# A change to a kernel

A Trainium2 kernel in Tile for eight cores. Each change is traced through the code before it is run; then its result is given, and at the end why.

## The inputs

From the reference program:

~~~python
kernel_name = 'mk_audio_tower_d1_tok_aud1d512_c5a754'
~~~

The reference program's inputs, by name, type and shape, before any split over the cores:

~~~text
x: bfloat16 [64, 80000]
L0_attn_Wk: bfloat16 [512, 32]
L0_attn_bk: bfloat16 [32]
L0_attn_Wq: bfloat16 [512, 32]
L0_attn_bq: bfloat16 [32]
L0_attn_Wv: bfloat16 [512, 512]
L0_attn_bv: bfloat16 [512]
L0_attn_set_weights: bfloat16 [4]
L0_attn_pos_freqs: bfloat16 [8]
L0_attn_Wg: bfloat16 [512, 512]
L0_attn_bg: bfloat16 [512]
L0_attn_pos_weight: bfloat16 [1]
L0_attn_Wo: bfloat16 [512, 512]
L0_attn_bo: bfloat16 [512]
L0_ffn_Wg: bfloat16 [512, 16]
L0_ffn_bg: bfloat16 [16]
L0_ffn_We: bfloat16 [16, 512, 512]
L0_ffn_be: bfloat16 [16, 512]
~~~

## The kernel

This version passes the check below. Parts that the changes do not touch are left out, as marked.

~~~python
import numpy as np
import ml_dtypes
import concourse.bass as bass
from concourse import mybir
from concourse.libnrt import PhysicalAddress, logical_to_physical_core_id, get_dma_mask_from_physical
BF = mybir.dt.bfloat16
F32 = mybir.dt.float32
U32 = mybir.dt.uint32
ACT = mybir.ActivationFunctionType
ALU = mybir.AluOpType
ENG = mybir.EngineType
PI = 3.1415925
NTOK = 157
PADT = 160
EPS = 1e-5
def input_shard_spec():
    return {"x": (("core_a", "core_b", "hbm"), None)}
def _consts():
# ... lines 19 to 29 left out
    c["dt"] = np.stack([D[0::2, :256].T, D[1::2, :256].T]).astype(np.float32).astype(bf)
    M = np.concatenate([0.5 * (Dc[:, :256] + Dc[:, 511:255:-1]), 0.5 * (Dc[:, :256] - Dc[:, 511:255:-1])], 1)
    c["dc"] = np.ascontiguousarray(M.reshape(4, 128, 4, 8, 16).transpose(3, 1, 0, 2, 4).reshape(8, 128, 256)).astype(np.float32).astype(bf)
    tp = np.arange(128)[:, None]
    tt = np.arange(PADT)[None, :]
    main = (tp <= tt).astype(np.float32)
    p = np.arange(128)
    bd = np.zeros((128, 4, 32), np.float32)
    for q in range(128):
        bd[q, q // 32, q % 32:] = 1.0
    valid = np.zeros((128, 4), np.float32)
    for q in range(128):
        if q % 32 < NTOK - 128:
            valid[q, q // 32] = 1.0
    c["cb"] = np.concatenate([np.eye(128), main, bd.reshape(128, 128), valid, np.ones((128, 1)), np.zeros((128, 3))], 1).astype(np.float32).astype(bf)
    f = np.zeros((128, 16 + 320 + 16), np.float32)
    cosrow = (p % 64) < 32
    f[:, 0] = np.where(cosrow, -1.0, 1.0)
    f[:, 1] = np.where(cosrow, -PI / 2, 0.0)
    f[:, 2] = np.where((p % 16) < 8, 0.25, 0.0)
    sidx = (p % 32) // 8
    for q in range(128):
        f[q, 3 + sidx[q]] = 1.0
        f[q, 7 + q // 32] = 1.0
    f[:, 11] = -0.5
    f[:, 12] = 0.5
    f[:, 16:176] = np.arange(PADT)[None, :]
    f[:, 176:336] = 1.0 / np.sqrt((np.arange(PADT)[None, :] + 1.0) * 8.0)
    f[:, 336:352] = np.arange(16)[None, :]
    c["cf"] = f
    c["dbar"] = dbar.astype(np.float32)[None, :].astype(bf)
    return c
def kernel(tc, ins, outs):
    nc = tc.nc
    out = outs[0]
    x = ins["x"]
    P = {k[3:]: v for k, v in ins.items() if k.startswith("L0_")}
    C = {k: nc.inline_tensor(v, name="c_" + k) for k, v in _consts().items()}
    V, S, G, T = nc.vector, nc.scalar, nc.gpsimd, nc.tensor
# ... lines 69 to 75 stand in the diff
            return psp.tile([128, 512], F32, name=name, tag="P", bufs=5)
        def pst():
# ... lines 78 to 84 stand in the diff
            e.dma_start(out=xg[g][:, 0:4, :], in_=x[4 * g:4 * g + 4, 0:65536].rearrange("b (p f) -> p b f", f=512))
            for j in range(4):
                e2.dma_start(out=xg[g][32 * j:32 * j + 28, 4, :],
                             in_=x[4 * g + j, 65536:156 * 512].rearrange("(p f) -> p f", f=512))
            e2.dma_start(out=xg[g][28:128:32, 4, 0:128], in_=x[4 * g:4 * g + 4, 156 * 512:80000])
        cb = cst.tile([128, 424], BF, name="cb")
        cf = cst.tile([128, 352], F32, name="cf")
# ... lines 92 to 104 stand in the diff
        nc.sync.dma_start(out=dc[:].rearrange("p k m -> p (k m)"), in_=C["dc"][bass.ds(pid, 1), :, :].rearrange("e p m -> p (e m)"))
        nc.sync.dma_start(out=wkq[:, :, 0:32], in_=wr(P["attn_Wk"]))
# ... lines 107 to 134 stand in the diff
        maskm = cb[:, 128:288]
        maskbd = cb[:, 288:416]
        validt = cb[:, 416:420]
        ones = cb[:, 420:421]
        def exp_neg(dst, z, shape, nm):
            th = wrk.tile(shape, F32, name=nm + "th")
            S.activation(th[:], z, ACT.Tanh, scale=0.5)
            dn = wrk.tile(shape, F32, name=nm + "dn")
            V.tensor_scalar(dn[:], th[:], -1.0, 1.0, ALU.mult, ALU.add)
            V.reciprocal(dn[:], dn[:])
            V.scalar_tensor_tensor(dst, th[:], 1.0, dn[:], ALU.add, ALU.mult)
        bkq = cst.tile([128, 1], F32, name="bkq")
        bg2 = cst.tile([128, 4], F32, name="bg2")
        swf = cst.tile([128, 4], F32, name="swf")
        swm = cst.tile([128, 1], F32, name="swm")
        swe = cst.tile([128, 4], F32, name="swe")
        sws = cst.tile([128, 1], F32, name="sws")
        wsel = cst.tile([128, 1], F32, name="wsel")
        wsj = cst.tile([128, 4], F32, name="wsj")
        wn = cst.tile([128, 160], BF, name="wn")
        cs = cst.tile([128, 1], F32, name="cs")
        csh = cst.tile([128, 1], F32, name="csh")
        def prep0():
            V.tensor_copy(bkq[:], bcol[:, 0:1])
            V.tensor_scalar(bg2[:], bgc[:], 0.5, None, ALU.mult)
            V.tensor_copy(swf[:], sw[:])
            V.reduce_max(swm[:], swf[:], axis=mybir.AxisListType.X)
            V.tensor_scalar(swf[:], swf[:], swm[:], None, ALU.subtract)
            exp_neg(swe[:], swf[:], [128, 4], "sw")
            V.reduce_sum(sws[:], swe[:], axis=mybir.AxisListType.X)
            V.reciprocal(sws[:], sws[:])
            V.tensor_tensor(wsj[:], swe[:], cf[:, 3:7], ALU.mult)
            V.reduce_sum(wsel[:], wsj[:], axis=mybir.AxisListType.X)
            V.tensor_scalar(wsel[:], wsel[:], sws[:], 0.5, ALU.mult, ALU.mult)
            V.tensor_scalar(wn[:], cf[:, 176:336], wsel[:], None, ALU.mult)
# ... lines 170 to 177 stand in the diff
        fg = fgt[:, :, :]
        def fw():
            pk_ = ps("pfk")
            for k in range(4):
                T.matmul(pk_[0:64, 0:64], lhsT=dc[:, k, :], rhs=wkq[:, k, :], start=(k == 0), stop=(k == 3))
            V.tensor_copy(fsl[:, 0:128].rearrange("p (a b n) -> p a b n", a=2, b=2),
                          pk_[0:64, 0:64].rearrange("p (a n) -> p a n", a=2)[:, :, None, :].to_broadcast([64, 2, 2, 32]))
            for n, w in ((128, wv), (640, wg)):
                pp = ps("pf")
# ... lines 187 to 202 stand in the diff
        atl = [cst.tile([128, 2, 4, 32], BF, name=f"atl{g}") for g in range(2)]
        def prep():
            frf = cst.tile([128, 1], F32, name="frf")
            V.tensor_copy(frf[64:80, :], fr[64:80, :])
            pf = cst.tile([128, 160], F32, name="pf")
            pr = cst.tile([128, 160], F32, name="pr")
            h = slice(64, 80)
            V.tensor_scalar(pf[h, :], cf[h, 16:176], frf[h, :], cf[h, 2:3], ALU.mult, ALU.add)
            V.tensor_scalar(pr[h, :], pf[h, :], 12582912.0, None, ALU.add)
            V.tensor_scalar(pr[h, :], pr[h, :], 12582912.0, None, ALU.subtract)
            V.tensor_tensor(pf[h, :], pf[h, :], pr[h, :], ALU.subtract)
            pk = cst.tile([128, 160], BF, name="pk")
            S.activation(pk[h, :], pf[h, :], ACT.Sin, scale=2 * PI)
            pq = cst.tile([128, 160], BF, name="pq")
            V.scalar_tensor_tensor(pq[h, :], pk[h, :], cs[h, :], cf[h, 176:336], ALU.mult, ALU.mult)
            pqn = cst.tile([128, 160], BF, name="pqn")
            V.scalar_tensor_tensor(pqn[h, :], pk[h, :], csh[h, :], cf[h, 176:336], ALU.mult, ALU.mult)
            for g in range(2):
                V.tensor_copy(kT[g][h, :, :], pk[h, None, :].to_broadcast([16, 4, 160]))
                V.tensor_copy(qT[g][h, :, :], pqn[h, None, :].to_broadcast([16, 4, 160]))
            pa = ps("pa")
            T.matmul(pa[:, 0:160], lhsT=pk[h, 0:128], rhs=pq[h, :], start=True, stop=True)
            pb = ps("pb")
            pkt = cst.tile([128, 4, 32], BF, name="pkt")
            V.tensor_copy(pkt[h, :, :], pk[h, None, 128:160].to_broadcast([16, 4, 32]))
            T.matmul(pb[:, 0:128], lhsT=pkt[h, :, :].rearrange("p a b -> p (a b)"),
                     rhs=pq[h, None, 128:160].to_broadcast([16, 4, 32]), start=True, stop=True)
            for g in range(2):
                G.tensor_copy(amat[1][:, 4, :], amat[0][:, 4, :]) if g else V.tensor_tensor(amat[g][:, 4, :], pa[:, 0:160], maskm, ALU.mult)
                G.tensor_copy(atl[1][:, 1, :, :], atl[0][:, 1, :, :]) if g else V.tensor_tensor(atl[g][:, 1, :, :].rearrange("p a b -> p (a b)"), pb[:, 0:128], maskbd, ALU.mult)
# ... lines 233 to 240 stand in the diff
        idx = two([128, 4, 8], "idx", U32)
# ... lines 242 to 262 stand in the diff
            V.tensor_tensor(var, mu, mu, ALU.mult)
            V.scalar_tensor_tensor(var, ssq, 1.0 / 512, var, ALU.mult, ALU.subtract)
            V.tensor_scalar(var, var, EPS, None, ALU.add)
# ... lines 266 to 272 stand in the diff
            S.activation(j1[:], xg[g][:, i, :], ACT.Square, accum_out=ssq1[g][:, i:i + 1])
        def mean1(g, i):
            j2 = wrk.tile([128, 512], BF, name="junkv", bufs=1)
            V.scalar_tensor_tensor(j2[:], xg[g][:, i, :], 1.0, dbar[:], ALU.mult, ALU.mult, accum_out=mu1[g][:, i:i + 1])
        def fold(E, g, i, m):
            E.tensor_tensor(uvs[g][:, i, 256 * m:256 * m + 256], xg[g][:, i, 0:256], xg[g][:, i, 511:255:-1],
                            ALU.subtract if m else ALU.add)
        def r1calc(g):
            var = wrk.tile([128, 5], F32, name="var1")
            rstd(var[:], ssq1[g][:], mu1[g][:], r1[g][:], 5)
            return var
        def s1calc(g, var):
            V.tensor_tensor(s1[g][:], var[:], r1[g][:], ALU.mult)
# ... lines 286 to 292 stand in the diff
            for c in range(4):
                T.transpose(pt[:, c, :], xss[g, i][:, 128 * c:128 * c + 128], ident)
            f = S.copy if E is S else E.tensor_copy
            if i < 4:
                f(xT[g][:, :, i, 0:128], pt[:])
            else:
                f(xTt[g][:], pt[:])
        def trt(g):
            G.tensor_copy(xT[g][:, :, :, 128:160], xTt[g][:].rearrange("p c (j t) -> p c j t", j=4))
        def kq(g, u):
            pk_ = ps("pkq")
            o = pk_[:, 0:320]
            for c in range(4):
                T.matmul(o, lhsT=fkq[:, c, :], rhs=xT[g][:, c, 2 * u:2 * u + 2, :], start=(c == 0), stop=(c == 3))
            t = wrk.tile([128, 320], F32, name="tkq")
            S.activation(t[:], o, ACT.Tanh, bias=bkq[:])
            V.scalar_tensor_tensor(t[:], t[:], cf[:, 0:1], t[:], ALU.mult, ALU.max)
            S.activation(kT[g][0:64, 2 * u:2 * u + 2, :], t[0:64, :].rearrange("p (b t) -> p b t", b=2), ACT.Sin,
                         scale=PI, bias=cf[0:64, 1:2])
            q = wrk.tile([128, 2, 160], BF, name="qraw")
            S.activation(q[64:128, :, :], t[64:128, :].rearrange("p (b t) -> p b t", b=2), ACT.Sin,
                         scale=PI, bias=cf[64:128, 1:2])
            V.tensor_tensor(qT[g][0:64, 2 * u:2 * u + 2, :], q[64:128, :, :],
                            wn[64:128, None, :].to_broadcast([64, 2, 160]), ALU.mult)
        def vval(g, i):
            if vv[g] is None:
                alloc(vv, g, "vv")
            pp = ps("pv")
            for c in range(4):
                T.matmul(pp[:], lhsT=tok(xT[g], xTt[g], c, i), rhs=fv[:, c, :], start=(c == 0), stop=(c == 3))
            V.tensor_tensor(vv[g][:, i, :], pp[:], bv[:], ALU.add)
        def gt(g, u, d):
            if th[g] is None:
                alloc(th, g, "th", (128, 4, 4, 160))
            pp = ps("pg")
            for c in range(4):
                T.matmul(pp[:, 0:320], lhsT=fg[:, c, 128 * d:128 * d + 128], rhs=xT[g][:, c, 2 * u:2 * u + 2, :],
                         start=(c == 0), stop=(c == 3))
            S.activation(th[g][:, d, 2 * u:2 * u + 2, :], pp[:, 0:320].rearrange("p (b t) -> p b t", b=2), ACT.Tanh,
                         scale=0.5, bias=bg2[:, d:d + 1])
        def am(g, u):
            pp = ps("pA")
            for b in range(2):
                T.matmul(pp[:, 160 * b:160 * b + 160], lhsT=kT[g][0:80, 2 * u + b, 0:128], rhs=qT[g][0:80, 2 * u + b, :],
                         start=(b == 0), stop=(b == 1), skip_group_check=True)
            V.tensor_tensor(amat[g][:, 2 * u:2 * u + 2, :], pp[:, 0:320].rearrange("p (b t) -> p b t", b=2),
                            maskm[:, None, :].to_broadcast([128, 2, 160]), ALU.mult)
        def amt(g):
            pp = ps("pAt")
            G.tensor_copy(kTt[g][0:80, :, :], kT[g][0:80, :, 128:160])
            T.matmul(pp[:, 0:128], lhsT=kTt[g][0:80, :, :].rearrange("p a b -> p (a b)"), rhs=qT[g][0:80, :, 128:160], start=True, stop=True)
            V.tensor_tensor(atl[g][:, 0, :, :].rearrange("p a b -> p (a b)"), pp[:, 0:128], maskbd, ALU.mult)
        def hs(g, i):
            if base[g] is None:
                alloc(base, g, "base")
            pp = ps("ph")
            for e in range(2):
# ... lines 350 to 356 stand in the diff
        bss = {}
        def hsb(g, i):
            G.tensor_tensor(base[g][:, i, :], bss[g, i][:], bo[:], ALU.add)
        def av(g, u, d):
            if tg[g] is None:
                alloc(tg, g, "tg", (128, 4, 4, 160))
            pp = pst2()
            dsl = slice(128 * d, 128 * d + 128)
            for b in range(2):
                j = 2 * u + b
                T.matmul(pp[:, b, 0:320], lhsT=vv[g][:, j, dsl], rhs=amat[g][:, j:5:4 - j, :], start=True, stop=False,
                         skip_group_check=True)
                T.matmul(pp[:, b, 0:320].rearrange("p (s t) -> p s t", s=2)[:, :, 128:160],
                         lhsT=vv[g][:, 4, dsl], rhs=atl[g][:, :, j, :], start=False, stop=True, skip_group_check=True)
            tm = wrk.tile([128, 2, 160], F32, name="tm")
            V.scalar_tensor_tensor(tm[:], th[g][:, d, 2 * u:2 * u + 2, :], 1.0, pp[:, :, 0:160], ALU.add, ALU.mult)
            V.tensor_tensor(tg[g][:, d, 2 * u:2 * u + 2, :], tm[:], pp[:, :, 160:320], ALU.add)
            G.tensor_copy(tgt[g][:, d, 64 * u:64 * u + 64].rearrange("p (j t) -> p j t", j=2), tg[g][:, d, 2 * u:2 * u + 2, 128:160])
        def rows(g, u):
            return slice(0, 128) if g == 0 else slice(64 * u, 64 * u + 64)
# ... lines 377 to 382 stand in the diff
                k = (1, 2, 4, 5)[i]
                for d in range(4):
                    T.matmul(pp[:], lhsT=tg[g][:, d, i, 0:128], rhs=wo[:, d, :], start=(d == 0), stop=(d == 3))
            else:
                q = rows(g, u)
                k = 3 * u
                for d in range(4):
# ... lines 390 to 424 stand in the diff
            V.tensor_copy(mh[:], pm[:, 0:8])
            V.tensor_tensor(ml[:], pm[:, 0:8], mh[:], ALU.subtract)
            pl = ps("pl")
            n = 0
            for j in range(2):
                for m in (mh, ml):
                    for c in range(4):
                        T.matmul(pl[:, 16 * j:16 * j + 16], lhsT=m[:, 2 * c + j:2 * c + j + 1].to_broadcast([128, 128]),
# ... lines 433 to 439 stand in the diff
                V.max(mx[:, j, :], lg[:, j, :])
                V.max_index(idx[g][:, j0 + j, :], mx[:, j, :], lg[:, j, :])
                iv = nc.sync.value_load(idx[g][0:1, j0 + j, 0:1], min_val=0, max_val=15)
# ... lines 443 to 467 stand in the diff
            pp = ps("py")
# ... lines 469 to 488 stand in the diff
                r = arm.logical % 8
                root = arm.logical - r
                rootp = logical_to_physical_core_id(root, arm.node_id_4, trn_type="TRN2")
                pa_ = PhysicalAddress.from_phys(rootp, node_id=arm.node_id_4)
                m = get_dma_mask_from_physical(arm.pa.phys, rootp)
                if r:
                    for g, i, u in lst:
                        q = slice(0, 128) if i < 4 else rows(g, u)
                        cc.remote_dma(land[g, i, u][q, r - 1, :], ot[g][q, i, :], remote_sem=cc.sems[lst0.index((g, i, u))], pid=pa_.pnc,
                                      routing_id=pa_.rid, dma_engine_mask=m)
                else:
                    tot = 0
                    for k in range(1, 8):
                        ph = logical_to_physical_core_id(root + k, arm.node_id_4, trn_type="TRN2")
                        tot += bin(get_dma_mask_from_physical(ph, rootp)).count("1")
                    cc.wait_entry_barrier(synchronizes=[land[ch][:] for ch in lst0])
                    for g, i, u in lst:
                        js = range(4) if g == 0 else range(2 * u, 2 * u + 2)
                        if i < 4:
                            nc.sync.dma_start(out=ov[4 * g + i, 0:128, 0, :], in_=ot[g][:, i, :])
                        else:
                            for j in js:
                                nc.sync.dma_start(out=ov[4 * g + j, 128:NTOK, 0, :], in_=ot[g][32 * j:32 * j + NTOK - 128, 4, :])
                        cc.wait_inc(cc.sems[lst0.index((g, i, u))], tot, acquire=[land[g, i, u][:]])
                        if i < 4:
                            nc.sync.dma_start(out=ov[4 * g + i, 0:128, 1:8, :], in_=land[g, i, u][:])
                        else:
                            for j in js:
                                nc.sync.dma_start(out=ov[4 * g + j, 128:NTOK, 1:8, :], in_=land[g, i, u][32 * j:32 * j + NTOK - 128, :, :])
        CH = [(0, 0, 0), (0, 1, 0), (0, 2, 0), (0, 3, 0), (0, 4, 1), (1, 0, 0), (1, 1, 0), (1, 4, 0), (1, 2, 0), (1, 3, 0), (1, 4, 1)]
        def inter(*lists):
            items = []
            for k, l in enumerate(lists):
                for n, f in enumerate(l):
                    items.append(((n + 0.5) / len(l), k, f))
            for _, _, f in sorted(items, key=lambda t: t[:2]):
# ... lines 525 to 625 stand in the diff
~~~

## The check

Each version is built for the chip and then run in the instruction-level simulator with its race detector on. The run must end, and the outputs must be finite and agree with the reference within bounds. A version can fail by a data race, a semaphore race, a deadlock, NaN or inf, wrong values, a read of memory that it has not written, or a refusal by the build. The simulator fills memory that was never written with NaN and refuses most reads of bytes that still belong to an earlier tile. Tile gives a tile its slot at its first write; tiles of one tag take their slots in the order in which the code first writes them, while other ready work may be reordered; a deadlock over slots is found when the kernel is built.

## Change 1, to the kernel above

~~~diff
--- before.py
+++ after.py
@@ -69,7 +69,7 @@
     We = P["ffn_We"]
     with tc.sbuf_pool(name="cst", bufs=1) as cst, \
          tc.sbuf_pool(name="wrk", bufs=2) as wrk, \
-         tc.sbuf_pool(name="wep", bufs=6) as wep, \
+         tc.sbuf_pool(name="wep", bufs=5) as wep, \
          tc.psum_pool(name="ps", bufs=1) as psp:
         S.preload_act_table_set("silu_and_others")
         def ps(name="ps"):
@@ -78,7 +78,7 @@
             return psp.tile([128, 4, 128], BF, name="pst", tag="A", bufs=1)
         def pst2():
             return psp.tile([128, 2, 512], F32, name="pst2", tag="T", bufs=1)
-        xg = [cst.tile([128, 5, 512], BF, name=f"xg{g}", tag="L", bufs=8) for g in range(2)]
+        xg = [cst.tile([128, 5, 512], BF, name=f"xg{g}", tag="L", bufs=10) for g in range(2)]
         for g in range(2):
             V.memset(xg[g][:, 4, :], 0.0)
         def load_x(g, e, e2):
@@ -92,13 +92,13 @@
         dbar = cst.tile([128, 512], BF, name="dbarb")
         dc = cst.tile([128, 4, 64], BF, name="dcs")
         dt = cst.tile([128, 4, 256], BF, name="dts")
-        wv = cst.tile([128, 4, 512], BF, name="wv", tag="L", bufs=8)
-        wg = cst.tile([128, 4, 512], BF, name="wg", tag="L", bufs=8)
+        wv = cst.tile([128, 4, 512], BF, name="wv", tag="L", bufs=10)
+        wg = cst.tile([128, 4, 512], BF, name="wg", tag="L", bufs=10)
         wo = cst.tile([128, 4, 512], BF, name="wo")
         wkq = cst.tile([128, 4, 64], BF, name="wkq")
         wr = lambda w: w.rearrange("(c p) d -> p c d", p=128)
         S.dma_start(out=dbar[:], in_=C["dbar"][0:1, :].to_broadcast([128, 512]))
-        load_x(0, nc.sync, S)
+        load_x(0, nc.sync, G)
         nc.sync.dma_start(out=wv[:], in_=wr(P["attn_Wv"]))
         nc.sync.dma_start(out=wg[:], in_=wr(P["attn_Wg"]))
         pid = nc.sync.partition_id()
@@ -107,28 +107,29 @@
         nc.sync.dma_start(out=wkq[:, :, 32:64], in_=wr(P["attn_Wq"]))
         nc.sync.dma_start(out=cf[:], in_=C["cf"][:, :])
         nc.sync.dma_start(out=cb[:], in_=C["cb"][:, :])
-        load_x(1, nc.sync, nc.sync)
         nc.sync.dma_start(out=dt[:], in_=C["dt"].rearrange("e (c p) k -> p (e c) k", p=128))
         def bcast(name, vec, n):
             t = cst.tile([128, n], BF, name=name)
-            G.dma_start(out=t[:], in_=vec[None, :].to_broadcast([128, n]))
+            nc.sync.dma_start(out=t[:], in_=vec[None, :].to_broadcast([128, n]))
             return t
+        bo = bcast("bo", P["attn_bo"], 512)
+        load_x(1, nc.sync, nc.sync)
         bcol = cst.tile([128, 4], BF, name="bcol")
         for i, b in enumerate(("bk", "bk", "bq", "bq")):
-            G.dma_start(out=bcol[32 * i:32 * i + 32, 0:1], in_=P["attn_" + b][:, None])
+            S.dma_start(out=bcol[32 * i:32 * i + 32, 0:1], in_=P["attn_" + b][:, None])
         bgc = cst.tile([128, 4], BF, name="bgc")
         with nc.allow_non_contiguous_dma(reason="small bias"):
-            G.dma_start(out=bgc[:], in_=P["attn_bg"].rearrange("(c p) -> p c", p=128))
+            nc.sync.dma_start(out=bgc[:], in_=P["attn_bg"].rearrange("(c p) -> p c", p=128))
         fr = cst.tile([128, 1], BF, name="fr")
         for o in (64, 72):
-            G.dma_start(out=fr[o:o + 8, :], in_=P["attn_pos_freqs"][:, None])
+            nc.sync.dma_start(out=fr[o:o + 8, :], in_=P["attn_pos_freqs"][:, None])
         bv = bcast("bv", P["attn_bv"], 512)
-        bo = bcast("bo", P["attn_bo"], 512)
         sw = bcast("sw", P["attn_set_weights"], 4)
         pw = bcast("pw", P["attn_pos_weight"], 1)
         fbg = bcast("fbg", P["ffn_bg"], 16)
         fwg = cst.tile([128, 4, 16], BF, name="fwg")
         nc.sync.dma_start(out=fwg[:], in_=wr(P["ffn_Wg"]))
+        nc.sync.dma_start(out=wo[:], in_=wr(P["attn_Wo"]))
         bea = cst.tile([16, 512], BF, name="bea")
         nc.sync.dma_start(out=bea[:], in_=P["ffn_be"][:, :])
         ident = cb[:, 0:128]
@@ -170,8 +171,8 @@
             S.activation(cs[:], pw[:], ACT.Tanh, scale=0.5)
             V.tensor_scalar(cs[:], cs[:], 0.5, 0.5, ALU.mult, ALU.add)
             V.tensor_scalar(csh[:], cs[:], -0.5, None, ALU.mult)
-        fkv = cst.tile([128, 4, 640], BF, name="fkv")
-        fgt = cst.tile([128, 4, 512], BF, name="fgt")
+        fkv = cst.tile([128, 4, 640], BF, name="fkv", tag="g5", bufs=12)
+        fgt = cst.tile([128, 4, 512], BF, name="fgt", tag="g5", bufs=12)
         fsl = cst.tile([64, 1152], BF, name="fsl")
         fkq = fkv[:, :, 0:128]
         fv = fkv[:, :, 128:640]
@@ -187,16 +188,12 @@
                 for k in range(4):
                     T.matmul(pp[0:64, :], lhsT=dc[:, k, :], rhs=w[:, k, :], start=(k == 0), stop=(k == 3))
                 S.copy(fsl[:, n:n + 512], pp[0:64, :])
-        def bcast_f():
-            parts = ((fkv, fsl[:, 0:640]), (fgt, fsl[:, 640:1152]))
-            with tc.collective(replica_groups=[list(range(8))], shared_outs=[f[:] for f, _ in parts], sems=2, alternate_barrier_sems=True) as cc:
-                for n, (dst, src) in enumerate(parts):
-                    cc.remote_dma_broadcast_einops(dst[:], src, remote_sem=cc.sems[n], repeat="R (c p) f -> S (R p) c f", sizes={"c": 4})
-                for n, (dst, src) in enumerate(parts):
-                    cc.wait_inc(cc.sems[n], 16, acquire=[dst[:]])
-        def late_loads():
-            V.tensor_copy(wo[0:1, 0, 0:1], fkv[0:1, 0, 0:1])
-            nc.sync.dma_start(out=wo[:], in_=wr(P["attn_Wo"]))
+        parts = ((fkv, fsl[:, 0:640]), (fgt, fsl[:, 640:1152]))
+        def bcast_f(cc):
+            for n, (dst, src) in enumerate(parts):
+                cc.remote_dma_broadcast_einops(dst[:], src, remote_sem=cc.sems[n], repeat="R (c p) f -> S (R p) c f", sizes={"c": 4})
+            for n, (dst, src) in enumerate(parts):
+                cc.wait_inc(cc.sems[n], 16, acquire=[dst[:]])
         kT = [cst.tile([128, 4, 160], BF, name=f"kT{g}") for g in range(2)]
         qT = [cst.tile([128, 4, 160], BF, name=f"qT{g}") for g in range(2)]
         amat = [cst.tile([128, 5, 160], BF, name=f"amat{g}") for g in range(2)]
@@ -233,8 +230,8 @@
         def two(shape, nm, dtype=BF):
             return [cst.tile(shape, dtype, name=f"{nm}{g}") for g in range(2)]
         def big(nm, n=5):
-            return [cst.tile([128, n, 512], BF, name=f"{nm}{g}", tag="g5", bufs=11) for g in range(2)]
-        xT = two([128, 4, 4, 160], "xT")
+            return [cst.tile([128, n, 512], BF, name=f"{nm}{g}", tag="g5", bufs=12) for g in range(2)]
+        xT = [cst.tile([128, 4, 4, 160], BF, name="xT0", tag="L", bufs=10), cst.tile([128, 4, 4, 160], BF, name="xT1")]
         xTt = two([128, 4, 128], "xTt")
         tgt = two([128, 4, 128], "tgt")
         kTt = two([128, 4, 32], "kTt")
@@ -242,21 +239,27 @@
         gate = two([128, 4], "gate", F32)
         gatet = two([128, 2], "gatet", F32)
         r1, s1, nm1, ssq1, mu1 = (two([128, 5], n, F32) for n in ("r1", "s1", "nm1", "ssq1", "mu1"))
-        r2, ssq2, sm2, mu2 = (two([128, 6], n, F32) for n in ("r2", "ssq2", "sm2", "mu2"))
+        r2, ssq2, sm2, sg = (two([128, 6], n, F32) for n in ("r2", "ssq2", "sm2", "sg"))
+        rb = two([128, 6], "rb")
+        rv = two([128, 4], "rv")
+        gr = two([128, 4], "gr", F32)
+        grt = two([128, 2], "grt", F32)
+        ohTt = two([16, 128], "ohTt")
         pmt = two([128, 4], "pmt", F32)
         base, vv, tg, th, h1, xn, xnT, ot = ([None, None] for _ in range(8))
         wes = [[None] * 4, [None] * 4]
+        ixf = two([128, 4], "ixf", F32)
         ohT = two([16, 4, 128], "ohT")
         land = {}
         def alloc_land(chunks):
             for ch in chunks:
-                land[ch] = cst.tile([128, 7, 512], BF, name="land%d%d%d" % ch, tag="L", bufs=8)
+                land[ch] = cst.tile([128, 7, 512], BF, name="land%d%d%d" % ch, tag="L", bufs=10)
             return [land[ch][:] for ch in chunks]
         for g in range(2):
             G.memset(ssq2[g][:], 0.0)
             G.memset(sm2[g][:], 0.0)
         def alloc(lst, g, nm, shape=(128, 5, 512)):
-            lst[g] = cst.tile(list(shape), BF, name=f"{nm}{g}", tag="g5", bufs=11)
+            lst[g] = cst.tile(list(shape), BF, name=f"{nm}{g}", tag="g5", bufs=12)
         def tok(t, tt, c, i):
             return t[:, c, i, 0:128] if i < 4 else tt[:, c, :]
         def rstd(var, ssq, mu, r, n):
@@ -266,7 +269,7 @@
             G.tensor_tensor(r, var, cf[:, 11:12].to_broadcast([128, n]), ALU.pow)
         ORD = (4, 0, 1, 2, 3)
         W4 = range(4)
-        uvs = [cst.tile([128, 5, 512], BF, name=f"uv{g}", tag="L", bufs=8) for g in range(2)]
+        uvs = [cst.tile([128, 5, 512], BF, name=f"uv{g}", tag="L", bufs=10) for g in range(2)]
         xss = {}
         def sq(g, i):
             j1 = wrk.tile([128, 512], BF, name="junka", bufs=1)
@@ -286,7 +289,7 @@
             V.tensor_scalar(s1[g][:], s1[g][:], 1.0, None, ALU.add)
             V.scalar_tensor_tensor(nm1[g][:], mu1[g][:], -1.0, r1[g][:], ALU.mult, ALU.mult)
         def scale(g, i):
-            xss[g, i] = wrk.tile([128, 512], BF, name="xs", bufs=4)
+            xss[g, i] = wrk.tile([128, 512], BF, name="xs", bufs=3)
             V.tensor_scalar(xss[g, i][:], uvs[g][:, i, :], r1[g][:, i:i + 1], None, ALU.mult)
         def tr(g, i, E):
             pt = pst()
@@ -350,7 +353,7 @@
                 for c in range(2):
                     T.matmul(pp[:, 256 * e:256 * e + 256], lhsT=tok(xT[g], xTt[g], 2 * e + c, i), rhs=dt[:, 2 * e + c, :],
                              start=(e == 0 and c == 0), stop=(c == 1), skip_group_check=True)
-            bs = wrk.tile([128, 512], BF, name="bs", bufs=4)
+            bs = wrk.tile([128, 512], BF, name="bs", bufs=3)
             S.activation(bs[:].rearrange("p (k e) -> p e k", e=2), pp[:].rearrange("p (e k) -> p e k", e=2), ACT.Identity,
                          scale=s1[g][:, i:i + 1], bias=nm1[g][:, i:i + 1])
             bss[g, i] = bs
@@ -377,6 +380,8 @@
         def wout(g, i, u=0):
             if h1[g] is None:
                 alloc(h1, g, "h1")
+                alloc(xn, g, "xn")
+                alloc(xnT, g, "xnT", (128, 5, 4, 128))
             pp = ps("po")
             if i < 4:
                 q = slice(0, 128)
@@ -390,35 +395,37 @@
                     T.matmul(pp[q, :], lhsT=tgt[g][:, d, q], rhs=wo[:, d, :], start=(d == 0), stop=(d == 3),
                              tile_position=(0, q.start))
             V.scalar_tensor_tensor(h1[g][q, i, :], pp[q, :], 1.0, base[g][q, i, :], ALU.mult, ALU.add, accum_out=sm2[g][q, k:k + 1])
+            V.tensor_scalar(xn[g][q, i, :], h1[g][q, i, :], 512.0, sm2[g][q, k:k + 1], ALU.mult, ALU.subtract)
             j1 = wrk.tile([128, 512], BF, name="junka", bufs=1)
-            S.activation(j1[q, :], h1[g][q, i, :], ACT.Square, accum_out=ssq2[g][q, k:k + 1])
+            S.activation(j1[q, :], xn[g][q, i, :], ACT.Square, scale=1.0 / 512, accum_out=ssq2[g][q, k:k + 1])
+        def t2(g, i, u=0):
+            q = slice(0, 128) if i < 4 else rows(g, u)
+            pt = pst()
+            for c in range(4):
+                T.transpose(pt[:, c, q], xn[g][q, i, 128 * c:128 * c + 128], ident[q, q])
+            S.copy(xnT[g][:, i, :, q], pt[:, :, q])
         def stats2(g, u):
             sl = slice(3 * u, 3 * u + 3)
-            V.tensor_scalar(mu2[g][:, sl], sm2[g][:, sl], 1.0 / 512, None, ALU.mult)
-            var = wrk.tile([128, 6], F32, name="var2")
-            rstd(var[:, sl], ssq2[g][:, sl], mu2[g][:, sl], r2[g][:, sl], 3)
-        def t2(g, i, u=0):
-            if xn[g] is None:
-                alloc(xn, g, "xn")
-                alloc(xnT, g, "xnT", (128, 5, 4, 128))
-            q, k = (slice(0, 128), (1, 2, 4, 5)[i]) if i < 4 else (rows(g, u), 3 * u)
-            V.tensor_scalar(xn[g][q, i, :], h1[g][q, i, :], mu2[g][q, k:k + 1], r2[g][q, k:k + 1], ALU.subtract, ALU.mult)
-            pt = pst()
-            for c in range(4):
-                T.transpose(pt[:, c, q], xn[g][q, i, 128 * c:128 * c + 128], ident[q, q])
-            S.copy(xnT[g][:, i, :, q], pt[:, :, q])
+            va = wrk.tile([128, 6], F32, name="var2")
+            G.tensor_scalar(va[:, sl], ssq2[g][:, sl], 1.0 / 512, EPS, ALU.mult, ALU.add)
+            G.tensor_tensor(r2[g][:, sl], va[:, sl], cf[:, 11:12].to_broadcast([128, 3]), ALU.pow)
+            G.tensor_copy(rb[g][:, sl], r2[g][:, sl])
+            if g or not u:
+                js = slice(0, 4) if g == 0 else slice(2 * u, 2 * u + 2)
+                G.tensor_scalar(rv[g][:, js], validt[:, js], r2[g][:, 3 * u:3 * u + 1], None, ALU.mult)
+            V.scalar_tensor_tensor(sg[g][:, sl], va[:, sl], 512.0, r2[g][:, sl], ALU.mult, ALU.mult)
         def logits(g, u):
             pm = ps("pm")
             j0 = 2 * u
             q = rows(g, u)
             for c in range(4):
                 csl = slice(128 * c, 128 * c + 128)
-                T.matmul(pm[:, 2 * c:2 * c + 2], lhsT=xn[g][q, 4, csl], rhs=validt[q, j0:j0 + 2], start=(c == 0), stop=False,
+                T.matmul(pm[:, 2 * c:2 * c + 2], lhsT=xn[g][q, 4, csl], rhs=rv[g][q, j0:j0 + 2], start=(c == 0), stop=False,
                          skip_group_check=True)
             for j in range(2):
                 for c in range(4):
                     csl = slice(128 * c, 128 * c + 128)
-                    T.matmul(pm[:, 2 * c + j:2 * c + j + 1], lhsT=xn[g][:, j0 + j, csl], rhs=ones, start=False,
+                    T.matmul(pm[:, 2 * c + j:2 * c + j + 1], lhsT=xn[g][:, j0 + j, csl], rhs=rb[g][:, 3 * u + 1 + j:3 * u + 2 + j], start=False,
                              stop=(j == 1 and c == 3), skip_group_check=True)
             mh = wrk.tile([128, 8], BF, name="mh")
             ml = wrk.tile([128, 8], BF, name="ml")
@@ -433,7 +440,7 @@
                                  rhs=fwg[:, c, :], start=(n == 0), stop=(n == 15), skip_group_check=True)
                         n += 1
             lg = wrk.tile([128, 2, 16], F32, name="lg")
-            V.scalar_tensor_tensor(lg[:], pl[:, 0:32].rearrange("p (a b) -> p a b", a=2), 1.0 / NTOK,
+            V.scalar_tensor_tensor(lg[:], pl[:, 0:32].rearrange("p (a b) -> p a b", a=2), 1.0 / (512 * NTOK),
                                    fbg[:, None, :].to_broadcast([128, 2, 16]), ALU.mult, ALU.add)
             mx = wrk.tile([128, 2, 8], F32, name="mx")
             for j in range(2):
@@ -443,25 +450,43 @@
                 w = wep.tile([128, 4, 512], BF, name="we")
                 nc.sync.dma_start(out=w[:], in_=We[bass.ds(iv, 1), :, :].rearrange("e (c p) d -> p (e c) d", p=128))
                 wes[g][j0 + j] = w
-            ixf = wrk.tile([128, 2, 1], F32, name="ixf")
-            V.tensor_copy(ixf[:], idx[g][:, j0:j0 + 2, 0:1])
-            oh = wrk.tile([128, 2, 16], BF, name="oh")
-            V.tensor_tensor(oh[:], cf[:, None, 336:352].to_broadcast([128, 2, 16]), ixf[:].to_broadcast([128, 2, 16]), ALU.is_equal)
+            tail = g == 1 or u == 1
+            nt = 3 if tail else 2
+            ixs = ixf[g]
+            V.tensor_copy(ixs[:, j0:j0 + 2, None], idx[g][:, j0:j0 + 2, 0:1])
+            i3 = wrk.tile([128, 3], F32, name="i3")
+            G.tensor_copy(i3[:, 0:2], ixs[:, j0:j0 + 2])
+            js = slice(0, 4) if g == 0 else slice(j0, j0 + 2)
+            if tail:
+                gj = wrk.tile([128, 4], F32, name="gj")
+                V.tensor_tensor(gj[:, js], ixs[:, js], cf[:, 7 + js.start:7 + js.stop], ALU.mult)
+                V.reduce_sum(i3[:, 2:3], gj[:, js], axis=mybir.AxisListType.X)
+            oh = wrk.tile([128, 3, 16], BF, name="oh")
+            V.tensor_tensor(oh[:, 0:nt, :], cf[:, None, 336:352].to_broadcast([128, nt, 16]),
+                            i3[:, 0:nt, None].to_broadcast([128, nt, 16]), ALU.is_equal)
+            V.tensor_tensor(oh[:, 0:2, :], oh[:, 0:2, :], sg[g][:, 3 * u + 1:3 * u + 3, None].to_broadcast([128, 2, 16]), ALU.mult)
+            kt = 3 * u if g else 0
+            if tail:
+                V.tensor_scalar(oh[:, 2, :], oh[:, 2, :], sg[g][:, kt:kt + 1], None, ALU.mult)
             po = pst()
-            for j in range(2):
+            for j in range(nt):
                 T.transpose(po[0:16, j, :], oh[:, j, :], ident)
             S.copy(ohT[g][:, j0:j0 + 2, :], po[0:16, 0:2, :])
+            if tail:
+                p = rows(g, u)
+                S.copy(ohTt[g][:, p], po[0:16, 2, p])
             V.tensor_tensor(lg[:], lg[:], mx[:, :, 0:1].to_broadcast([128, 2, 16]), ALU.subtract)
             ex = wrk.tile([128, 2, 16], F32, name="ex")
             exp_neg(ex[:], lg[:], [128, 2, 16], "eg")
             gs = gate[g][:, j0:j0 + 2]
             V.reduce_sum(gs, ex[:], axis=mybir.AxisListType.X)
             V.reciprocal(gs, gs)
-            js = slice(0, 4) if g == 0 else slice(j0, j0 + 2)
-            if g or u:
+            V.scalar_tensor_tensor(gr[g][:, j0:j0 + 2], gs, 1.0 / 512, r2[g][:, 3 * u + 1:3 * u + 3], ALU.mult, ALU.mult)
+            if tail:
                 gj = wrk.tile([128, 4], F32, name="gj")
                 V.tensor_tensor(gj[:, js], gate[g][:, js], cf[:, 7 + js.start:7 + js.stop], ALU.mult)
                 V.reduce_sum(gatet[g][:, u:u + 1], gj[:, js], axis=mybir.AxisListType.X)
+                V.scalar_tensor_tensor(grt[g][:, u:u + 1], gatet[g][:, u:u + 1], 1.0 / 512, r2[g][:, kt:kt + 1], ALU.mult, ALU.mult)
         def ff(g, j):
             if ot[g] is None:
                 alloc(ot, g, "ot")
@@ -469,20 +494,18 @@
             for c in range(4):
                 T.matmul(pp[:], lhsT=xnT[g][:, j, c, :], rhs=wes[g][j][:, c, :], start=(c == 0), stop=False)
             T.matmul(pp[:], lhsT=ohT[g][:, j, :], rhs=bea[:], start=False, stop=True)
-            V.scalar_tensor_tensor(ot[g][:, j, :], pp[:], gate[g][:, j:j + 1], h1[g][:, j, :], ALU.mult, ALU.add)
+            V.scalar_tensor_tensor(ot[g][:, j, :], pp[:], gr[g][:, j:j + 1], h1[g][:, j, :], ALU.mult, ALU.add)
         def fft(g, u=1):
             js = range(4) if g == 0 else range(2 * u, 2 * u + 2)
             p = rows(g, u)
             pp = ps("pyt")
-            for c in range(5):
+            for c in range(4):
                 for j in js:
                     q = slice(32 * j, 32 * j + 32)
-                    if c < 4:
-                        T.matmul(pp[q, :], lhsT=xnT[g][:, 4, c, q], rhs=wes[g][j][:, c, :], start=(c == 0), stop=False,
-                                 tile_position=(0, 32 * j))
-                    else:
-                        T.matmul(pp[q, :], lhsT=ohT[g][:, j, q], rhs=bea[:], start=False, stop=True, tile_position=(0, 32 * j))
-            V.scalar_tensor_tensor(ot[g][p, 4, :], pp[p, :], gatet[g][p, u:u + 1], h1[g][p, 4, :], ALU.mult, ALU.add)
+                    T.matmul(pp[q, :], lhsT=xnT[g][:, 4, c, q], rhs=wes[g][j][:, c, :], start=(c == 0), stop=False,
+                             tile_position=(0, 32 * j), skip_group_check=True)
+            T.matmul(pp[p, :], lhsT=ohTt[g][:, p], rhs=bea[:], start=False, stop=True, tile_position=(0, p.start), skip_group_check=True)
+            V.scalar_tensor_tensor(ot[g][p, 4, :], pp[p, :], grt[g][p, u:u + 1], h1[g][p, 4, :], ALU.mult, ALU.add)
         ov = out.rearrange("(r b) t d -> b t r d", b=8)
         def send(cc, lst0, lst):
             for arm in tc.SwitchCoreId([ENG.Pool, ENG.SP], n=128):
@@ -525,101 +548,93 @@
                 f[0](*f[1:])
         MAIN = range(4)
         with tc.manual_schedule(engines={ENG.DVE, ENG.Activation, ENG.Pool}):
-            for i in (0, 1, 2, 3, 4):
-                sq(0, i)
-                fold(V, 0, i, 0)
-                fold(G, 0, i, 1)
-            for i in (0, 1, 2, 3, 4):
-                mean1(0, i)
-            v0 = r1calc(0)
-            fw()
-            for i in ORD:
+            with tc.collective(replica_groups=[list(range(8))], shared_outs=[f[:] for f, _ in parts], sems=2, alternate_barrier_sems=True) as cc:
+                for i in MAIN:
+                    sq(0, i)
+                    fold(V, 0, i, 0)
+                    fold(G, 0, i, 1)
+                for i in MAIN:
+                    mean1(0, i)
+                sq(0, 4)
+                fold(V, 0, 4, 0)
+                fold(G, 0, 4, 1)
+                mean1(0, 4)
+                v0 = r1calc(0)
+                fw()
+                bcast_f(cc)
+            for i in (4, 0, 1):
                 scale(0, i)
             s1calc(0, v0)
-            bcast_f()
             tr(0, 4, V)
             trt(0)
-            for i in MAIN:
-                fold(V, 1, i, 0)
-                fold(G, 1, i, 1)
-                tr(0, i, S)
-            for i in MAIN:
-                mean1(1, i)
-                sq(1, i)
+            scale(0, 2)
+            tr(0, 0, V)
+            scale(0, 3)
+            for i in (1, 2, 3):
+                tr(0, i, S if i % 2 else V)
+            for i in ORD:
                 hs(0, i)
-            fold(V, 1, 4, 0)
-            fold(G, 1, 4, 1)
-            mean1(1, 4)
-            sq(1, 4)
-            hsb(0, 0)
-            hs(0, 4)
-            v1 = r1calc(1)
-            prep0()
-            for i in ORD:
-                scale(1, i)
-            s1calc(1, v1)
-            tr(1, 4, V)
-            trt(1)
-            for i in MAIN:
-                tr(1, i, S if i % 2 else V)
-            for i in (1, 2, 3, 4):
                 hsb(0, i)
-        late_loads()
+        prep0()
         prep()
+        for i in MAIN:
+            sq(1, i)
+            fold(V, 1, i, 0)
+            fold(G, 1, i, 1)
+            mean1(1, i)
+        sq(1, 4)
+        fold(V, 1, 4, 0)
+        fold(G, 1, 4, 1)
+        mean1(1, 4)
+        v1 = r1calc(1)
         for u in range(2):
             kq(0, u)
         inter([(vval, 0, i) for i in ORD], [(am, 0, 0), (am, 0, 1), (amt, 0)])
+        for i in ORD:
+            scale(1, i)
+            tr(1, i, S if i % 2 else V)
+            if i == 4:
+                trt(1)
+        s1calc(1, v1)
         inter([(gt, 0, u, d) for u in range(2) for d in W4])
         inter([(av, 0, u, d) for u in range(2) for d in W4],
               [(kq, 1, u) for u in range(2)] + [(gt, 1, u, d) for u in range(2) for d in W4])
-        wout(0, 4)
-        wout(0, 0)
-        wout(0, 1)
-        stats2(0, 0)
-        wout(0, 2)
-        wout(0, 3)
-        stats2(0, 1)
+        HP = tc.high_priority
+        def chain(g, u, tiles):
+            for i in tiles:
+                wout(g, i, u)
+            stats2(g, u)
+        def lg_(g, u, tiles):
+            for i in tiles:
+                t2(g, i, u)
+            with HP(offset=200):
+                logits(g, u)
+        chain(0, 0, (4, 0, 1))
+        chain(0, 1, (2, 3))
         inter([(am, 1, 0), (am, 1, 1), (amt, 1)])
         inter([(vval, 1, i) for i in ORD])
-        with tc.manual_schedule(engines={ENG.SP}):
-            t2(0, 4)
-            t2(0, 0)
-            t2(0, 1)
-            logits(0, 0)
-            t2(0, 2)
-            t2(0, 3)
-            logits(0, 1)
-            A = CH[0:8]
-            B = CH[8:11]
-            with tc.collective(replica_groups=[list(range(8))], shared_outs=alloc_land(A), sems=8, alternate_barrier_sems=True) as cc:
+        with tc.manual_schedule(engines={ENG.SP, ENG.Pool}):
+            lg_(0, 0, (4, 0, 1))
+            lg_(0, 1, (2, 3))
+            with tc.collective(replica_groups=[list(range(8))], shared_outs=alloc_land(CH[0:8] + CH[8:10]), sems=11, alternate_barrier_sems=True) as cc:
+                land[1, 4, 1] = land[1, 4, 0]
                 inter([(av, 1, 0, d) for d in W4], [(hs, 1, i) for i in ORD], [(hsb, 1, i) for i in ORD])
                 ff(0, 0)
                 ff(0, 1)
-                wout(1, 4, 0)
-                wout(1, 0)
-                wout(1, 1)
-                stats2(1, 0)
-                send(cc, A, CH[0:2])
+                with HP(offset=100):
+                    chain(1, 0, (4, 0, 1))
+                send(cc, CH, CH[0:2])
                 inter([(av, 1, 1, d) for d in W4], [(ff, 0, 2), (ff, 0, 3), (fft, 0)])
-                t2(1, 4, 0)
-                t2(1, 0)
-                t2(1, 1)
-                logits(1, 0)
-                send(cc, A, CH[2:5])
-                wout(1, 4, 1)
-                wout(1, 2)
-                wout(1, 3)
-                stats2(1, 1)
+                lg_(1, 0, (4, 0, 1))
+                send(cc, CH, CH[2:5])
+                with HP(offset=100):
+                    chain(1, 1, (4, 2, 3))
+                lg_(1, 1, (4, 2, 3))
                 ff(1, 0)
                 ff(1, 1)
                 fft(1, 0)
-                t2(1, 4, 1)
-                t2(1, 2)
-                t2(1, 3)
-                logits(1, 1)
-                send(cc, A, CH[5:8])
-            with tc.collective(replica_groups=[list(range(8))], shared_outs=alloc_land(B), sems=3, alternate_barrier_sems=True) as cc:
+                send(cc, CH, CH[5:8])
                 ff(1, 2)
                 ff(1, 3)
                 fft(1, 1)
-                send(cc, B, B)
+                send(cc, CH, CH[8:11])
~~~

### Trace

1. The hunks, in the diff's order.
   - `wep` goes from 6 to 5 slots. Tag `L` goes from 8 to 10.
   - The loads change queues: `load_x(0, nc.sync, G)`, the `bcast` loads to sync, `bcol` to S. `bo`, `wo` and `load_x(1)` change place.
   - `fkv` and `fgt` move into tag `g5`, now 12 slots. `bcast_f` takes an outer `cc`, and `late_loads` goes.
   - `xT0` moves to tag `L`. `mu2` goes. New are `sg`, `rb`, `rv`, `gr`, `grt`, `ohTt` and a persistent `ixf`. `xs` and `bs` go from 4 to 3 slots.
   - `wout`, `t2`, `stats2`, `logits`, `ff` and `fft` carry the normalisation factor differently.
   - The schedule has two collectives. The second has 11 semaphores and one shared landing tile for `(1,4,0)` and `(1,4,1)`.

2. Space, in bytes per partition. `wep` gives −4096, `L` +2×7168 = +14336, `fkv` and `fgt` −9216, `g5` +5120, `xT0` −5120, `xs` −1024, `bs` −1024. The sum is −1024. With 32-byte padding, `rb`, `rv`, `gr` and `grt` add 256, `ohTt` 512 and `i3` 64. `oh` grows from 64 to 96 in two slots, +64. `ixf` trades 64 for 64. `sg` replaces `mu2`. The total is −1024 + 896 = −128, so the new version is no larger.

3. Early loads. Does a removed ordering leave a reader unserved? `late_loads` only delayed the load of `wo`; `wo` is its own tile, and `wout` is traced after the DMA. `bo`, `bcol`, `bgc` and `fr` keep their names and are written before their readers. The moved loads neither cast nor accumulate, so HWDGE may issue them.

4. Tag `L`, 10 slots. First writes are `xg0`, `xg1`, `wv`, `wg`, `uv0`, `xT0`, `uv1`: seven tiles. Ten landing tiles then need every slot. The last readers are: `wv` and `wg` in `fw`; `xg1` in `sq`, `fold` and `mean1`; `uv1` in `scale(1, i)`; `xT0` in `hs(0)`, `kq(0)`, `vval(0)` and `gt(0)`. All are traced before `alloc_land`. `hs(1, i)` inside the collective reads `xT1`, which is not in `L`. No cycle.

5. Tag `g5`, 12 slots for 18 tiles. The code's first writes run `fkv`, `fgt`, `base0`, `vv0`, `th0`, `tg0`, `th1`, `h1_0`, `xn0`, `vv1`, `xnT0`, then in the second collective `tg1` (twelfth), `base1`, `ot0`, `h1_1`, `xn1`, `xnT1`, `ot1`. Six reuses are needed. `fkv` ends at `vval(1)`, `fgt` at `gt(1)`, `base0` and `tg0` at `chain(0, ...)`, `vv0` and `th0` at `av(0)`: six, all earlier. The shapes `[4,640]`, `[5,512]`, `[4,4,160]` and `[5,4,128]` are all 5120 bytes.
   Could a peer still be writing `fkv` when it is reused? `cc.wait_inc(cc.sems[n], 16, acquire=[dst[:]])` comes before its first reader.

6. `wep`, five slots for eight expert tiles. `logits(0,0)` and `logits(0,1)` take four, `wes[1][0]` the fifth. The sixth needs a group-0 tile released; `fft(0)`, the last reader of all four, stands in the `inter` before `lg_(1, 0, ...)`. That frees four, enough for the sixth to eighth. SP is in program order, and `send(cc, CH, CH[0:2])` waits for chunks from `ff(0,0)` and `ff(0,1)`, traced above it on each core. `CH[2:5]` needs `ff(0,2)`, `ff(0,3)` and `fft(0)`, also above.

7. Manual start. `xs` has three slots: tiles 4, 0, 1, then 2 reuses 4 after `tr(0, 4, V)`, and 3 reuses 0 after `tr(0, 0, V)`. On DVE, the copy freeing the single `A` bank for `tr(0,0)` precedes `scale(0,3)`, so the wait is met. `bs` alternates `hs`, `hsb`, so three slots suffice. `prep0` writes `cs`, `csh` and `wn` before `prep` and `kq`.

8. Arithmetic. `xn` = 512·h1 − sum = 512(h1 − mu). Square with scale 1/512 accumulates Σ(h1 − mu)², so `va` = variance + EPS and `r2` = va^−0.5. `sg` = 512·va·r2 = 512·sqrt(va). In `ff`, `gr` = gate·r2/512 turns `xnT`·We into the normalised product, and `sg`·be into be exactly once. In `logits`, `rb` or `rv` supplies r2 and `1.0 / (512 * NTOK)` removes the 512. The formulas agree. The bf16 rounding of `rb` adds about as much noise as the old bf16 rounding of `xn`, so an expert flip is only a small risk.

9. Columns and unwritten bytes. Tile k indices are (1,2,4,5), tail 3u. For g = 0, column 3 is never computed by `wout`; `ssq2` is memset to 0, so va = EPS and r2 ≈ 316, finite. The g = 0 tail uses `kt` = 0, and `rv[0]` columns 0 to 3 are written at u = 0. For g = 1, rows outside `rows` also hold the memset value. `ixs[:, js]` at g = 0, u = 1 reads four columns, two written at u = 0 in the same persistent tile. `oh[:, 2, :]` is written when `nt` is 3 and transposed only then. `gatet[0]` and `grt[0]` column 1 match `fft(0)` with u = 1.

10. `fft` in PSUM. Each quadrant gets its own start matmul at c = 0. The last matmul, K = 16 over `pp[p, :]`, has `start=False`. The Trainium skill's PSUM page says `first_mm` clears only the bank in the quadrants written, and that bits are set per quadrant and column. So 128 or 64 output partitions all add onto set bits. For g = 1 its column start is 0 or 64, matching the output start. TensorE writes complete in program order per the TensorE page, and each operand is bf16 in SBUF.
   Row tiles: the earlier matmuls use all rows and the last only 16. The PSUM page warns about different row tiles in one bank at once; here both start at row 0, so the row position is the same.

11. Pool operands. `G.tensor_scalar` on `ssq2` and `validt`, the `pow`, and the copies to `rb` and `i3` all read and write SBUF only. No PSUM operand reaches GpSimd.

12. Shared landing tile. `alloc_land(CH[0:8] + CH[8:10])` makes ten; `land[1, 4, 1] = land[1, 4, 0]` covers the eleventh key. Do the two chunks overlap? Senders write `land[g, i, u][q, r - 1, :]` with `rows(1,0)` = 0:64 and `rows(1,1)` = 64:128. The root reads rows from 0 and 32 after the first wait, from 64 and 96 after the second. Semaphores are `lst0.index` 7 and 10, distinct, and `sems=11` covers both. The first `acquire` names the whole tile while the second chunk may be in flight. That is a declaration; the printed accesses are disjoint, and each read follows its own wait.

13. Nothing found fails. The riskiest new access is the shared landing tile, closed by `return slice(0, 128) if g == 0 else slice(64 * u, 64 * u + 64)` with separate semaphores. Next come the full ten-slot turnover in `L` and the expert choice under the rounding of `rb`. The forecast is a pass, with some doubt over the whole-tile acquire.

Verdict before the run: it passes the check (chance of passing: 77 in 100).

### Result

The version passed the check.

## Why change 1 passed

A near version deadlocked:

~~~text
concourse.bass_interp.DeadlockException: Deadlock detected!
Tile pst_327 (needed by I-328, InstMatmult from kernel.py::297) is waiting for a slot of tag 'A' of pool 'ps' (bufs=1); all of that tag's slots are held by pst_320.
Tile xs_315 (needed by I-316, InstTensorScalarPtr from kernel.py::293) is waiting for a slot of tag 'xs' (without tag= or offset=, a tile's tag is its name) of pool 'wrk' (bufs=3); all of that tag's slots are held by xs_309, xs_311, xs_313.
If the tiles on a line above must be live at the same time, raise bufs= for their tag or give some of them another tag.
[cut]
~~~

From that version to this one:

~~~diff
--- before.py
+++ after.py
@@ -563,10 +563,13 @@
                 fw()
                 bcast_f(cc)
-            for i in ORD:
+            for i in (4, 0, 1):
                 scale(0, i)
             s1calc(0, v0)
             tr(0, 4, V)
             trt(0)
-            for i in MAIN:
+            scale(0, 2)
+            tr(0, 0, V)
+            scale(0, 3)
+            for i in (1, 2, 3):
                 tr(0, i, S if i % 2 else V)
             for i in ORD:
~~~

The place most easily broken is the opening, where `xs` has `bufs=3` for five scaled tiles and tag `A` has one bank. DVE keeps its written order there. The near version put `for i in ORD:` with all five `scale` calls before any `tr`.

The numbers step by two from `xs_309` to `xs_315`, one for each tile and one for its instruction, and the three instructions of `s1calc` fill 317 to 319 between I-316 and `pst_320`. So `xs_315` is the fifth scale, `scale(0, 3)`, and `xs_309`, `xs_311`, `xs_313` are tiles 0, 1 and 2. Tile 4's slot can be released by its transposes alone, since the bank is free for them. `scale(0, 3)` needs the slot of tile 0, so it needs the transposes of `tr(0, 0)`. Those need `pst_327`, and the bank is held by `pst_320`, tile 4's transpose. The copy out of that bank is `tr(0, 4, V)`, on DVE behind `scale(0, 3)`: a cycle.

This version issues `for i in (4, 0, 1):` first and puts `scale(0, 3)` after `tr(0, 4, V)` and `tr(0, 0, V)`. The bank's copy is then ahead of the wait. The earlier kernel kept all five scales together, but with `bufs=4` the fifth waited only for tile 4. The rule comes from the message and the manual schedule in the code; the build finds it, so no program exists.

On a chip. No chip run of this version is shown, and a pass in the simulator leaves that open.

The trace in hindsight. The forecast was right, and step 7 decided it: "the copy freeing the single `A` bank for `tr(0,0)` precedes `scale(0,3)`" is the exact edge whose absence deadlocked the near version.

Step 5 errs on order: "`tg1` (twelfth), `base1`". In that `inter`, five `hs` and `hsb` calls start at 0.1 and four `av` at 0.125, so `base1` is twelfth and `tg1` thirteenth. Six reuses still follow, served by the same six releases.

Step 8's "adds about as much noise" is an estimate; the run bounds its effect only for the tested inputs. The whole-tile `acquire` doubt of step 12 did no harm in this run.

To carry over. When a tag loses a slot under a manually ordered engine, trace which release each later first write needs, and check that no copy needed for that release, such as the one emptying a single-slot PSUM tag, is queued behind it on the same engine.
